# A change to a kernel

A Trainium2 kernel in raw Bass. Each change is traced through the code before it is run; then its result is given, and at the end why.

## The inputs

From the reference program:

~~~python
kernel_name = 'mk_adj_preln_d1_adj_r2_3d3795'
_drawn_inputs = setup_inputs
def setup_inputs(seed: int=0):
    np.random.seed(seed)
    _w = jnp.asarray
    def _rec_inputs():
        import jax
        import jax.numpy as jnp
        _gk = jax.random.key(seed)
        x = -1.394e-06 + 0.9999 * jax.random.normal(jax.random.fold_in(_gk, 1), (8192, 256), jnp.float32)
        _a = jax.random.bernoulli(jax.random.fold_in(_gk, 2), 0.000488281, (8192, 8192))
        _a = jnp.logical_or(_a, jnp.swapaxes(_a, -1, -2))
        _a = jnp.logical_or(_a, jnp.eye(8192, dtype=bool))
        adj = _a.astype(jnp.int32)
        return (x, adj)
    x, adj = _rec_inputs()
    def _L0_gnn_setup():
        import jax, jax.numpy as jnp
        import numpy as np
        N = 4096
        IN_F = 256
        OUT_F = 256
        ALPHA = 0.2
        NEG_BIG = -9000000000000000.0
        key = jax.random.key(seed)
        k1, k2, k3, k4 = jax.random.split(key, 4)
        adjacency = jax.random.randint(k1, (N, N), 0, 2, dtype=jnp.int32)
        features = jax.random.normal(k2, (N, IN_F), dtype=jnp.float32)
        W = jax.random.normal(k3, (IN_F, OUT_F), dtype=jnp.float32) * (1.0 / np.sqrt(IN_F))
        attn = jax.random.normal(k4, (2 * OUT_F, 1), dtype=jnp.float32) * 0.05
        return {'adjacency': adjacency, 'features': features, 'W': W, 'attn': attn}
    _L0_gnn_all = _L0_gnn_setup()
    _L0_gnn_in = {k: v for k, v in _L0_gnn_all.items() if k in ('W', 'attn')}
    del _L0_gnn_all
    return {'x': x, 'adj': adj, 'L0_gnn_W': _L0_gnn_in['W'], 'L0_gnn_attn': _L0_gnn_in['attn']}
def setup_inputs(seed=0):
    import zlib
    import numpy as np
    out = dict(_drawn_inputs(seed))
    spreads = {}
    factors = {}
    for name, (base, spread) in spreads.items():
        noise = np.random.default_rng([zlib.crc32(name.encode()), seed]).standard_normal(out[name].shape)
        drawn = base * np.exp(spread * noise) if base else spread * noise
        out[name] = jnp.asarray(drawn.astype(out[name].dtype))
    for name, factor in factors.items():
        out[name] = (out[name] * factor).astype(out[name].dtype)
    return out
~~~

## The kernel

This version passes the check below. Parts that the changes do not touch are left out, as marked.

~~~python
import concourse.bass as bass
from concourse import mybir
from contextlib import ExitStack
import math
FP32 = mybir.dt.float32
FP16 = mybir.dt.float16
FP8 = mybir.dt.float8e4
BF16 = mybir.dt.bfloat16
I32 = mybir.dt.int32
ALU = mybir.AluOpType
ACT = mybir.ActivationFunctionType
AX = mybir.AxisListType
PART = 128
SLOPE = 0.2
# ... lines 15 to 24 left out
NEWTON_STEPS = 3
def gat_kernel(nc, x, adj, W, attn, out):
    N, F = x.shape
    O = W.shape[1]
    TILES = N // PART
    GROUP = 8
    GROUPS = TILES // GROUP
    KC = F // PART
    HC = O + 2
    RING = 4
    ROWS = 4
    QUADS = TILES // ROWS
    WIDE = ROWS * PART
    PIECE = 512
    PIECES = N // PIECE
    BLOCKS = 2
    STAGES = TILES // BLOCKS
    PER_PIECE = PIECE // (BLOCKS * PART)
    VALUE_STEPS = 4
    LEAD = 2
    AHEAD = 4
    x_tiles = x.rearrange("(m p k) f -> p m (k f)", p=PART, k=ROWS)
# ... lines 47 to 49 left out
    CHUNK = 2048
# ... lines 51 to 56 left out
    with ctx:
        def sb(name, shape, dt):
            return ctx.enter_context(nc.sbuf_tensor(name, shape, dt))
        def sem(name):
            return ctx.enter_context(nc.semaphore(name))
        ident = sb("ident", [PART, PART], FP32)
        ident_bf = sb("ident_bf", [PART, PART], BF16)
        ones = sb("ones", [PART, PART], FP32)
        minus_half = sb("minus_half", [PART, 1], FP32)
        w_ext = sb("w_ext", [PART, KC, HC], FP32)
        s_all = sb("s_all", [PART, 2, TILES], FP32)
# ... lines 68 to 73 stand in the diff
        kept = sb("kept", [PART, 6], FP32)
        within = sb("within", [PART, 1], FP32)
        all_within = sb("all_within", [PART, 1], FP32)
        over_any = sb("over_any", [PART, 1], I32)
        w_sq = sb("w_sq", [PART, KC, O], FP32)
        ur_bias = sb("ur_bias", [PART, 1], FP32)
        rT = sb("rT", [TILES, PART], FP32)
        values = sb("values", [PART, TILES * (2 * O + 2)], FP16)
# ... lines 82 to 84 left out
        x_in = arena[:, :].rearrange("p (t f) -> p t f", t=TILES)
# ... lines 86 to 95 left out
        arena2 = sb("arena2", [PART, 2 * GROUP * (HC + O)], FP32)
        H = 2 * GROUP * HC
        h_buf = arena2[:, 0:H].rearrange("p (b t f) -> p b t f", b=2, t=GROUP)
        scaled_h = arena2[:, H:H + 2 * GROUP * O].rearrange("p (b t f) -> p b t f", b=2, t=GROUP)
        HALF = 2 * BLOCKS * WIDE
        Q = ROWS * O
        at = HALF
        acc_sb = arena2[:, at:at + ROWS * (O + 2)].rearrange("p (r f) -> p r f", r=ROWS)
        at += ROWS * (O + 2)
        y = arena2[:, at:at + Q]
        expm = arena2[:, at + Q:at + 2 * Q]
        x_plus = arena2[:, at + 2 * Q:at + 3 * Q]
        elu_neg = arena[:, ADJ + MASK + 2 * CUT:ADJ + MASK + 2 * CUT + Q]
        arena3 = sb("arena3", [PART, 2 * RING * F], FP32)
        feat = arena3[:, 0:RING * F].rearrange("p (b f) -> p b f", b=RING)
# ... lines 111 to 122 stand in the diff
        s2_bc = arena[:, 0:N]
        score = arena[:, N:2 * N]
        g_adj = arena2[:, 0:CHUNK].bitcast(I32)
# ... lines 126 to 129 left out
        s2T = sb("s2T", [TILES, PART], FP32)
        s1_cur = sb("s1_cur", [PART, 1], FP32)
        neg_max = sb("neg_max", [PART, 2], FP32)
        g_den = sb("g_den", [PART, 2], FP32)
        attn_bc = sb("attn_bc", [PART, 2, O], FP32)
        scratch = sb("scratch", [PART, O], FP32)
        stats = sb("stats", [PART, GROUP, 6], FP32)
# ... lines 137 to 144 left out
        ring = [ctx.enter_context(nc.psum_tensor(f"ring{i}", [PART, 512], FP32)) for i in range(RING)]
        acc = [ctx.enter_context(nc.psum_tensor(f"acc{i}", [PART, 512], FP32)) for i in range(ROWS)]
        ps_pairs = [ring[i][:, :].bitcast(BF16)[:, 0:WIDE] for i in range(RING)]
        ps_mask = [ring[i][:, 0:WIDE // 2].bitcast(FP8).rearrange("p (w two) -> p two w", two=BLOCKS)
                   for i in range(RING)]
# ... lines 150 to 161 stand in the diff
        feat_ready = sem("feat_ready")
        featT_done = sem("featT_done")
        featT_ready = sem("featT_ready")
        h_done = sem("h_done")
        h_ready = sem("h_ready")
        d_ready = sem("d_ready")
        value_step = sem("value_step")
# ... lines 169 to 174 stand in the diff
        sT_done = sem("sT_done")
        diag_ready = sem("diag_ready")
        glob_done = sem("glob_done")
        bias_ready = sem("bias_ready")
        rT_ready = sem("rT_ready")
        u_ready = sem("u_ready")
        r_stored = sem("r_stored")
        h_stored = [sem("h_stored0"), sem("h_stored1")]
        norms_done = sem("norms_done")
        norms_read = sem("norms_read")
        glob_read = sem("glob_read")
# ... lines 186 to 212 left out
        r_loaded = sem("r_loaded")
        r_ready = sem("r_ready")
# ... lines 215 to 221 left out
        acc_copied = [sem(f"acc_copied{r}") for r in range(ROWS)]
# ... lines 223 to 240 left out
        def in_general(eng, general):
            eng.wait_ge(over_ready, 1)
            with eng.If(eng.value_load(over_any[0:1, 0:1], min_val=0, max_val=1) != 0):
# ... lines 244 to 265 stand in the diff
                    sync.wait_ge(h_ready, (g + 1) * GROUP)
# ... lines 267 to 273 stand in the diff
                load_adj(0, e)
            store_h(GROUPS // 2 - 1)
            sync.wait_ge(rT_ready, 1)
            sync.dma_start(r_dram, rT[:, :]).then_inc(r_stored, 16)
# ... lines 278 to 285 stand in the diff
                        .then_inc(r_loaded, 16)
                for e in range(PIECES):
                    if e + RING < PIECES:
                        sync.wait_ge(mask_ready, 2 * (PIECES * q + e + 1))
                        load_adj(q, e + RING)
                    elif not last:
                        sync.wait_ge(mask_ready, 2 * (PIECES * q + e + 1))
                        load_adj(q + 1, e + RING - PIECES)
                    if e == 7:
# ... lines 295 to 300 left out
                        sync.dma_start(x_quad[:, :].rearrange("p (m f) -> p m f", m=1),
                                       x_tiles[:, bass.ds(q, 1), :]).then_inc(x_back, 16)
# ... lines 303 to 322 left out
            def general():
                for b in range(2):
                    sync.wait_ge(h_stored[b], 16 * (GROUPS // 2))
# ... lines 326 to 330 left out
                sync.dma_start(s2_bc, s2_row.to_broadcast([PART, N])).then_inc(g_s2_loaded, 16)
# ... lines 332 to 336 left out
        def _(pool):
            pool.memset(ones[:, :], 1.0).then_inc(const_ready, 1)
            pool.memset(ident[:, :], 0.0).then_inc(const_ready, 1)
            pool.wait_ge(const_ready, 2)
            pool.affine_select(out=ident[:, :], in_=ident[:, :], compare_op=ALU.not_equal, fill=1.0,
                               base=0, pattern=[[-1, PART]], channel_multiplier=1).then_inc(const_ready, 1)
            pool.wait_ge(const_ready, 3)
            pool.tensor_copy(ident_bf[:, :], ident[:, :]).then_inc(const_ready, 1)
# ... lines 345 to 350 stand in the diff
                                        value_hi[:, bass.ts(g, GROUP), 0:O], ALU.subtract) \
                    .then_inc(lo_cut, 1)
# ... lines 353 to 359 stand in the diff
                                            d_scaled[:, b, :].unsqueeze(2).to_broadcast([PART, GROUP, O]),
                                            ALU.mult).then_inc(scaled_ready, 1)
                    if not (first and b == 0):
                        cut_lo(g - 1, 1 - b)
            rounds(pool, GROUPS // 2, two_groups)
            cut_lo(GROUPS - 1, 1)
            with pool.Fori(0, QUADS - 1) as q:
                pool.wait_ge(pos_ready, q + 1)
                pool.wait_ge(x_back, 16 * q + 16)
                nc.gpsimd.tensor_tensor(x_plus, pos_part[:, :], x_quad[:, :], ALU.add).then_inc(xp_ready, 1)
                pool.wait_ge(expm_ready, q + 1)
                pool.nop(nofuse=True)
                nc.gpsimd.tensor_scalar(elu_neg, expm, -1.0, 1.0, ALU.add, ALU.mult).then_inc(elu_ready, 1)
# ... lines 373 to 377 left out
        def _(act):
            LAG = 3
            def h_out(g, b, i, first, pair_no):
                act.wait_ge(h_done, g * GROUP + i + 1)
                if i == 0 and not first:
                    act.wait_ge(scaled_ready, g - 1)
                    act.wait_ge(value_step, (g - 1) * VALUE_STEPS)
                    act.wait_ge(h_stored[b], 16 * pair_no)
                nc.scalar.activation(h_buf[:, b, i, :], ps_h[i % RING], ACT.Copy).then_inc(h_ready, 1)
            def make_d(g, b):
                act.wait_ge(h_ready, (g + 1) * GROUP)
                nc.scalar.activation(d_col[:, b, :], h_buf[:, b, :, O + 1], ACT.Exp, scale=SLOPE) \
                    .then_inc(d_ready, 1)
            def cut_hi(g, b):
                act.wait_ge(scaled_ready, g + 1)
                nc.scalar.activation(value_hi[:, bass.ts(g, GROUP), 0:O], scaled_h[:, b, :, :], ACT.Copy) \
                    .then_inc(hi_cut, 1)
            def two_groups(k, first, last):
                for b in range(2):
                    g = 2 * k + b
                    start = first and b == 0
                    for i in range(GROUP):
# ... lines 400 to 403 left out
                        nc.scalar.activation(feat[:, i % RING, :], x_in[:, g * GROUP + i, :], ACT.Relu,
                                             bias=shift[:, b, i:i + 1], scale=rstd[:, b, i:i + 1]) \
# ... lines 406 to 408 left out
                        elif not start:
                            h_out(g - 1, 1 - b, i - LAG + GROUP, first, k)
                        if i == LAG - 1 and not start:
                            make_d(g - 1, 1 - b)
                        if i == 7 and not start:
                            cut_hi(g - 1, 1 - b)
                    if last and b == 1:
                        for i in range(GROUP - LAG, GROUP):
# ... lines 417 to 428 stand in the diff
                    act.wait_ge(pT_done, PER_PIECE * (PIECES * q + e - RING + 1))
                act.nop(nofuse=True)
                rows = slice(half * ROWS // 2, (half + 1) * ROWS // 2)
                nc.scalar.activation(mask[:, e % RING, rows, :], adj_in[:, e % RING, rows, :], ACT.Sign,
# ... lines 433 to 442 stand in the diff
                else:
                    act.wait_ge(stage_summed, STAGES * q + STAGES)
                nc.scalar.activation(acc_sb[:, r, :], acc[r][:, 0:O + 2], ACT.Copy) \
                    .then_inc(acc_copied[r], 1)
            def rows_y(q):
                act.wait_ge(rden_ready, q + 1)
                for r in range(ROWS):
                    last = nc.scalar.activation(y[:, r * O:(r + 1) * O], acc_sb[:, r, 0:O], ACT.Copy,
                                                scale=den[:, 1, r:r + 1])
                last.then_inc(y_ready, 1)
            def elu_exp(q, last=False):
                act.wait_ge(y_ready, q + 1)
                nc.scalar.activation(neg_part[:, :], y, ACT.Relu, scale=-1.0).then_inc(neg_ready, 1)
                act.wait_ge(neg_ready, q + 1)
                nc.scalar.activation(expm, neg_part[:, :], ACT.Exp, scale=-1.0).then_inc(expm_ready, 1)
                if not last:
                    nc.scalar.activation(pos_part[:, :], y, ACT.Relu).then_inc(pos_ready, 1)
            def quad(q, first, last):
                for c in range(STAGES):
                    s = STAGES * q + c
                    act.wait_ge(p_ready, s + 1)
                    if not (first and c < RING):
# ... lines 465 to 470 stand in the diff
                    if c == 5 and not first:
                        rows_y(q - 1)
                    e = c // PER_PIECE + RING - 1
                    if e < PIECES:
                        make_mask(q, e, c % PER_PIECE, first)
                    elif not last:
                        make_mask(q + 1, e - PIECES, c % PER_PIECE, False)
                    if c == 11 and not first:
                        elu_exp(q - 1)
            rounds(act, QUADS, quad)
            for r in range(ROWS):
# ... lines 482 to 484 left out
            def general():
                with act.Fori(0, TILES) as t:
                    act.wait_ge(g_max_ready, t + 1)
# ... lines 488 to 494 stand in the diff
                        .then_inc(g_expm_ready, 1)
            in_general(act, general)
        @block.vector
        def _(dve):
            NORM = GROUP + 4 + 3 * NEWTON_STEPS
            def measure(g, b, k, i):
                if i == 0:
                    dve.wait_ge(x_loaded[b], 16 * k + 16)
                nc.vector.bn_stats(stats[:, i, :], x_in[:, g * GROUP + i, :]).then_inc(norm_step, 1)
            def normalise(g, b, part, has_before):
                done = g * NORM
                if part == 0:
                    dve.wait_ge(norm_step, done + GROUP)
                    dve.nop(nofuse=True)
                    for i in range(GROUP):
                        last = nc.vector.bn_aggr(mean_var[:, i, :], stats[:, i, :])
                    last.then_inc(norm_step, 1)
                    dve.wait_ge(norm_step, done + GROUP + 1)
                    nc.vector.tensor_scalar(var_eps[:, :], mean_var[:, :, 1], LN_EPS, None, ALU.add) \
                        .then_inc(norm_step, 1)
                    dve.wait_ge(norm_step, done + GROUP + 2)
                    nc.vector.tensor_scalar(seed[:, :], var_eps[:, :].bitcast(I32), 1, None,
                                            ALU.logical_shift_right).then_inc(norm_step, 1)
                    dve.wait_ge(norm_step, done + GROUP + 3)
                    if has_before:
                        dve.wait_ge(feat_ready, (g - 1) * GROUP)
                    nc.vector.tensor_scalar(rstd[:, b, :].bitcast(I32), seed[:, :], -1.0, RSQRT_SEED,
                                            ALU.mult, ALU.add).then_inc(norm_step, 1)
                    return
                n = done + GROUP + 4 + 3 * (part - 1)
                dve.wait_ge(norm_step, n)
                nc.vector.tensor_tensor(newton[:, :], rstd[:, b, :], rstd[:, b, :], ALU.mult) \
                    .then_inc(norm_step, 1)
                dve.wait_ge(norm_step, n + 1)
                nc.vector.scalar_tensor_tensor(out=newton[:, :], in0=newton[:, :], scalar=-0.5,
                                               in1=var_eps[:, :], op0=ALU.mult, op1=ALU.mult) \
                    .then_inc(norm_step, 1)
                dve.wait_ge(norm_step, n + 2)
                nc.vector.scalar_tensor_tensor(out=rstd[:, b, :], in0=newton[:, :], scalar=1.5,
                                               in1=rstd[:, b, :], op0=ALU.add, op1=ALU.mult) \
                    .then_inc(norm_step, 1)
                if part == NEWTON_STEPS:
                    dve.wait_ge(norm_step, n + 3)
                    nc.vector.scalar_tensor_tensor(out=shift[:, b, :], in0=mean_var[:, :, 0], scalar=-1.0,
# ... lines 539 to 552 stand in the diff
                nc.vector.tensor_tensor(value_hi[:, bass.ts(g, GROUP), O + 1], d_scaled[:, b, :],
                                        value_hi[:, bass.ts(g, GROUP), O], ALU.subtract) \
                    .then_inc(value_step, 1)
            def two_groups(k, first, last):
                for b in range(2):
                    g = 2 * k + b
                    start = first and b == 0
                    ahead = not (last and b == 1)
                    for i in range(GROUP):
# ... lines 562 to 565 left out
                        if start and i == RING - 1:
# ... lines 567 to 569 left out
                            nc.vector.tensor_reduce(ext[:, 4:5], ps_norm, op=ALU.min, axis=AX.X) \
# ... lines 571 to 573 left out
                        if i < 4 and ahead:
                            measure(g + 1, 1 - b, k + b, 2 * i)
                            measure(g + 1, 1 - b, k + b, 2 * i + 1)
                        if 4 <= i <= 4 + NEWTON_STEPS and ahead:
# ... lines 578 to 583 stand in the diff
                for a in range(2):
                    if n:
                        dve.wait_ge(wa_step, n)
                    nc.vector.scalar_tensor_tensor(out=scratch[:, :], in0=w_ext[:, k, 0:O], scalar=1.0,
                                                   in1=attn_bc[:, a, :], op0=ALU.mult, op1=ALU.mult,
# ... lines 589 to 620 stand in the diff
                    nc.vector.tensor_scalar(kept[:, i:i + 1], glob[:, i:i + 1], limit, None, ALU.is_le) \
                        .then_inc(over_step, 1)
                for i, a, b, op in ((2, 2, 0, ALU.subtract), (5, 1, 0, ALU.add)):
                    nc.vector.tensor_tensor(kept[:, i:i + 1], glob[:, a:a + 1], glob[:, b:b + 1], op) \
# ... lines 625 to 632 left out
            def decide():
# ... lines 634 to 640 left out
                nc.vector.tensor_scalar(all_within[:, :], den[:, 0, 1:2], within[:, 0:1], None, ALU.mult) \
                    .then_inc(within_ready, 1)
                dve.wait_ge(within_summed, 1)
                nc.vector.tensor_scalar(over_any[:, :], ps_within, float(PART), None, ALU.is_lt) \
                    .then_inc(over_ready, 1)
# ... lines 646 to 655 stand in the diff
                    dve.wait_ge(lo_ready, s - RING + 1)
                dve.nop(nofuse=True)
                for j in range(BLOCKS):
                    part = slice(j * WIDE, (j + 1) * WIDE)
                    last = nc.vector.scalar_tensor_tensor(
                        out=pT[c % RING][:, part], in0=r_bc[:, :], scalar=u_col[:, c * BLOCKS + j:c * BLOCKS + j + 1],
                        in1=ps_mask[c % RING][:, j, :], op0=ALU.max, op1=ALU.mult)
                last.then_inc(p_ready, 1)
            def cut_p(q, c):
                dve.wait_ge(hi_ready, STAGES * q + c + 1)
# ... lines 666 to 678 left out
            def quad(q, first, last):
                for c in range(STAGES):
                    if c + LEAD < STAGES:
                        weigh(q, c + LEAD, first)
                    elif not last:
                        weigh(q + 1, c + LEAD - STAGES, False)
                    cut_p(q, c)
                    if not first:
# ... lines 687 to 694 stand in the diff
            decide()
            dve.wait_ge(y_ready, QUADS)
            dve.wait_ge(x_back, 16 * QUADS)
            dve.wait_ge(out_ready, QUADS - 1)
            nc.vector.scalar_tensor_tensor(out=x_plus, in0=y, scalar=0.0, in1=x_quad[:, :],
# ... lines 700 to 705 left out
            def general():
                STEPS = 3 * CHUNKS + 1
                def scores(t, c):
                    done = t * STEPS + 3 * c + 1
                    dve.wait_ge(g_step, done)
# ... lines 711 to 714 left out
                    part = slice(c * CHUNK, (c + 1) * CHUNK)
                    nc.vector.tensor_scalar(raw, s2_bc[:, part], s1_cur[:, 0:1], None, ALU.add) \
                        .then_inc(g_step, 1)
                    dve.wait_ge(g_step, done + 1)
                    nc.vector.scalar_tensor_tensor(out=leaky, in0=raw, scalar=SLOPE, in1=raw,
                                                   op0=ALU.mult, op1=ALU.max).then_inc(g_step, 1)
                    dve.wait_ge(g_step, done + 2)
# ... lines 722 to 726 left out
                nc.vector.tensor_copy(s2T[:, :], ring[0][0:TILES, 0:PART]).then_inc(g_s2T_ready, 1)
                dve.wait_ge(g_s2_loaded, 16)
                with dve.Fori(0, TILES) as t:
                    nc.vector.tensor_copy(s1_cur[:, :], s_all[:, 0, bass.ds(t, 1)]).then_inc(g_step, 1)
# ... lines 731 to 738 left out
                    for n in range(FOUR):
                        dve.wait_ge(g_wT_done, FOUR * t + n + 1)
                        if n >= 2:
                            dve.wait_ge(g_summed, FOUR * t + n - 1)
                        nc.vector.tensor_copy(wT[:, n % 2, :], ring[n % 2][:, :]).then_inc(g_wT_ready, 1)
                    dve.wait_ge(g_w_ready, t + 1)
# ... lines 745 to 755 stand in the diff
                    dve.wait_ge(g_expm_ready, t + 1)
                    nc.vector.scalar_tensor_tensor(out=out_quad[:, 0:O], in0=neg_part[:, O:2 * O],
                                                   scalar=-1.0, in1=x_quad[:, F:2 * F],
# ... lines 759 to 762 left out
        def _(pe):
            def transpose_feat(g, i, start):
# ... lines 765 to 768 left out
                for k in range(KC):
                    last = nc.tensor.transpose(ps_feat[i % RING][:, k * PART:(k + 1) * PART],
                                               feat[:, i % RING, k * PART:(k + 1) * PART], ident[:, :])
                last.then_inc(featT_done, 1)
            def h_product(g, i, start):
                n = g * GROUP + i
                pe.wait_ge(featT_ready, n + 1)
                if not (start and i < RING):
                    pe.wait_ge(h_ready, n - RING + 1)
                for k in range(KC):
                    last = nc.tensor.matmul(ps_h[i % RING], featT[:, i % RING, k * PART:(k + 1) * PART],
                                            w_ext[:, k, :], start=(k == 0), stop=(k == KC - 1))
                last.then_inc(h_done, 1)
            def two_groups(k, first, last):
                for b in range(2):
                    g = 2 * k + b
# ... lines 785 to 790 stand in the diff
                            h_product(g - 1, GROUP - 1, False)
# ... lines 792 to 808 stand in the diff
                    pe.wait_ge(mask_ready, 2 * (PIECES * q + c // PER_PIECE + 1))
                if not (start and c < RING):
                    pe.wait_ge(p_ready, s - RING + 1)
                for r in range(ROWS):
                    last = nc.tensor.transpose(ps_pairs[c % RING][:, r * PART:(r + 1) * PART],
                                               mask_pairs[:, c // PER_PIECE % RING, r, c % PER_PIECE, :],
                                               ident_bf[:, :])
                last.then_inc(pT_done, 1)
            def add_hi(c, j, r):
# ... lines 818 to 820 left out
                nc.tensor.matmul(acc[r][:, 0:O], w, value_lo[:, node, :], start=False, stop=False)
            def add_lo(c, j, r):
                node = c * BLOCKS + j
                w = pT_lo[:, c % RING, j * WIDE + r * PART:j * WIDE + (r + 1) * PART]
                return nc.tensor.matmul(acc[r][:, 0:O + 1], w, value_hi[:, node, 0:O + 1],
                                        start=False, stop=(node == TILES - 1))
            def quad(q, first, last):
# ... lines 828 to 835 stand in the diff
                                pe.wait_ge(acc_copied[r], q)
                            for j in range(BLOCKS):
                                add_hi(c, j, r)
                    if c + AHEAD < STAGES:
                        transpose_mask(q, c + AHEAD, first)
                    elif not last:
                        transpose_mask(q + 1, c + AHEAD - STAGES, False)
# ... lines 843 to 848 left out
                    else:
                        for r in range(ROWS):
                            for j in range(BLOCKS):
                                add_hi(c, j, r)
                            for j in range(BLOCKS):
# ... lines 854 to 864 stand in the diff
            nc.tensor.matmul(ps_within, ones[:, :], all_within[:, :], start=True, stop=True) \
                .then_inc(within_summed, 1)
            def general():
                pe.wait_ge(g_h_loaded, 16)
                nc.tensor.transpose(ring[0][0:TILES, 0:PART], s_all[:, 1, :], ident[:, :]) \
                    .then_inc(g_s2T_done, 1)
                def transpose_w(t, n):
                    if n >= 2:
                        pe.wait_ge(g_wT_ready, FOUR * t + n - 1)
                    for j in range(4):
                        at = (4 * n + j) * PART
                        last = nc.tensor.transpose(ring[n % 2][:, j * PART:(j + 1) * PART],
                                                   score[:, at:at + PART], ident[:, :])
                    last.then_inc(g_wT_done, 1)
                with pe.Fori(0, TILES) as t:
                    pe.wait_ge(g_w_ready, t + 1)
                    transpose_w(t, 0)
                    for n in range(FOUR):
# ... lines 883 to 885 left out
                        for j in range(4):
                            node = 4 * n + j
                            last = nc.tensor.matmul(acc[0][:, 0:O], wT[:, n % 2, j * PART:(j + 1) * PART],
                                                    h_all[:, node, :], start=(node == 0),
                                                    stop=(node == TILES - 1))
                        last.then_inc(g_summed, 1)
# ... lines 892 to 909 left out
~~~

## The check

Each version is built for the chip and then run in the instruction-level simulator with its race detector on. The run must end, and the outputs must be finite and agree with the reference within bounds. A version can fail by a data race, a semaphore race, a deadlock, NaN or inf, wrong values, a read of memory that it has not written, or a refusal by the build. The simulator fills memory that was never written with NaN and refuses most reads of bytes that still belong to an earlier tile. The race detector takes semaphore waits and drains, with what follows from them, as order. Queue order serves between TensorE's matmuls and transposes, except in the row-tile case below; on another engine it does not order a compute instruction's write after an earlier compute instruction's read, whatever the distance. It also counts as data races, when nothing orders them, two engines on one PSUM bank and 32-partition quadrant, reads included; two matmuls from different row tiles of one tiling mode into one bank and quadrant; and two Pool instructions in which different Q7 cores both read or both write the same 16 partitions, the cores being counted from each operand's start partition. A wait on an engine's compute instruction covers its earlier compute instructions. Most reads of SBUF or PSUM bytes last written under another tensor's name are refused, padding included.

## Change 1, to the kernel above

~~~diff
--- before.py
+++ after.py
@@ -68,6 +68,7 @@
         u_col = sb("u_col", [PART, TILES], FP32)
         EXT = 5
         ext = sb("ext", [PART, EXT], FP32)
+        top = sb("top", [1, 1], FP32)
         row_max = sb("row_max", [EXT, 1], FP32)
         row_diag = sb("row_diag", [EXT, EXT], FP32)
         glob = sb("glob", [PART, EXT], FP32)
@@ -111,12 +112,13 @@
         featT = arena3[:, RING * F:2 * RING * F].rearrange("p (b f) -> p b f", b=RING)
         pT = [half[:, i * BLOCKS * WIDE:(i + 1) * BLOCKS * WIDE] for half in (arena2, arena3) for i in range(2)]
         r_in = sb("r_in", [PART, WIDE], FP32)
+        s1_diag = r_in[:, :].rearrange("p (r n) -> p r n", r=ROWS)
         r_bc = sb("r_bc", [PART, WIDE], FP32)
         x_quad = sb("x_quad", [PART, Q], FP32)
         pos_part = sb("pos_part", [PART, Q], FP32)
         neg_part = sb("neg_part", [PART, Q], FP32)
         out_quad = sb("out_quad", [PART, Q], FP32)
-        mean_part = sb("mean_part", [PART, Q], FP32)
+        g_y = sb("g_y", [PART, Q], FP32)
         den = sb("den", [PART, 2, ROWS], FP32)
         least_den = sb("least_den", [PART, ROWS], FP32)
         h_all = values[:, 0:TILES * 2 * O].bitcast(FP32).rearrange("p (t f) -> p t f", t=TILES)
@@ -150,12 +152,13 @@
         ps_feat = [ring[i][:, 0:F] for i in range(RING)]
         ps_h = [acc[i][:, 0:HC] for i in range(RING)]
         ps_norm = ring[RING - 1][:, F:F + O]
-        ps_ext = ring[0]
+        ps_top, ps_s, ps_s1, ps_ext = acc
         ps_within = ring[0][:, 0:1]
-        ps_s = ring[1]
         w_loaded = sem("w_loaded")
         const_ready = sem("const_ready")
+        w_sq_ready = sem("w_sq_ready")
         wa_step = sem("wa_step")
+        x_first = sem("x_first")
         x_loaded = [sem("x_loaded0"), sem("x_loaded1")]
         norm_step = sem("norm_step")
         norm_ready = sem("norm_ready")
@@ -169,6 +172,12 @@
         scaled_ready = sem("scaled_ready")
         hi_cut = sem("hi_cut")
         lo_cut = sem("lo_cut")
+        top_ready = sem("top_ready")
+        topT_done = sem("topT_done")
+        top_row_ready = sem("top_row_ready")
+        top_done = sem("top_done")
+        s1_diag_ready = sem("s1_diag_ready")
+        s1_done = sem("s1_done")
         ext_ready = sem("ext_ready")
         ext_step = sem("ext_step")
         extT_done = sem("extT_done")
@@ -244,22 +253,22 @@
                 general()
         @block.sync
         def _(sync):
-            def load_x(k, first, last):
-                for b in range(2):
-                    if not first:
-                        sync.wait_ge(x_loaded[b], 16 * k)
-                    sync.dma_start(x_in[:, bass.ts(2 * k + b, GROUP), :]
-                                   .rearrange("p (m k) f -> p m (k f)", k=ROWS),
-                                   x_tiles[:, bass.ts(2 * k + b, GROUP // ROWS), :]).then_inc(x_loaded[b], 16)
+            def load_x(k, b):
+                sync.dma_start(x_in[:, bass.ts(2 * k + b, GROUP), :]
+                               .rearrange("p (m k) f -> p m (k f)", k=ROWS),
+                               x_tiles[:, bass.ts(2 * k + b, GROUP // ROWS), :]).then_inc(x_loaded[b], 16)
             def load_adj(q, e):
                 sync.dma_start(adj_in[:, e % RING, :, :],
                                adj_tiles[:, bass.ds(q, 1), :, e * PIECE:(e + 1) * PIECE]
                                .rearrange("p m k c -> p (m k) c")) \
                     .then_inc(adj_loaded[e % RING], 16)
+            sync.dma_start(x_in[:, 0:ROWS, :].rearrange("p k f -> p (k f)"), x_tiles[:, 0, :]).then_inc(x_first, 16)
+            sync.dma_start(x_in[:, ROWS:GROUP, :].rearrange("p k f -> p (k f)"), x_tiles[:, 1, :]) \
+                .then_inc(x_loaded[0], 16)
             for k in range(KC):
                 sync.dma_start(w_ext[:, k, 0:O], W[k * PART:(k + 1) * PART, :]).then_inc(w_loaded, 16)
             sync.dma_start(attn_bc[:, :, :], attn_rows.to_broadcast([PART, 2, O])).then_inc(w_loaded, 16)
-            load_x(0, True, False)
+            load_x(0, 1)
             def store_h(k):
                 for b in range(2):
                     g = 2 * k + b
@@ -267,7 +276,9 @@
                     sync.dma_start(h_dram[:, bass.ts(g, GROUP), :], h_buf[:, b, :, 0:O]) \
                         .then_inc(h_stored[b], 16)
             with sync.Fori(1, GROUPS // 2) as k:
-                load_x(k, False, False)
+                for b in range(2):
+                    sync.wait_ge(x_loaded[b], 16 * k)
+                    load_x(k, b)
                 store_h(k - 1)
             sync.wait_ge(feat_ready, TILES // 2)
             for e in range(RING):
@@ -278,8 +289,6 @@
             sync.wait_ge(r_stored, 16)
             r_rows = r_dram.rearrange("(q r) p -> q (r p)", r=ROWS)
             def quad(q, first, last):
-                if first:
-                    sync.dma_start(r_in[:, :], r_rows[0:1, :].to_broadcast([PART, WIDE])).then_inc(r_loaded, 16)
                 if not last:
                     sync.wait_ge(r_ready, q + 1)
                     sync.dma_start(r_in[:, :], r_rows[bass.ds(q + 1, 1), :].to_broadcast([PART, WIDE])) \
@@ -345,6 +354,9 @@
             pool.memset(minus_half[:, :], -0.5).then_inc(const_ready, 1)
             pool.memset(least_den[:, :], 1.0).then_inc(least_ready, 1)
             pool.memset(out_quad[:, :], 0.0).then_inc(out_stored, 16)
+            pool.wait_ge(w_loaded, 16 * (KC + 1))
+            nc.gpsimd.tensor_tensor(w_sq[:, :, :], w_ext[:, :, 0:O], w_ext[:, :, 0:O], ALU.mult) \
+                .then_inc(w_sq_ready, 1)
             def cut_lo(g, b):
                 pool.wait_ge(hi_cut, g + 1)
                 nc.gpsimd.tensor_tensor(value_lo[:, bass.ts(g, GROUP), :], scaled_h[:, b, :, :],
@@ -353,7 +365,7 @@
             def two_groups(k, first, last):
                 for b in range(2):
                     g = 2 * k + b
-                    pool.wait_ge(value_step, g * VALUE_STEPS + 1)
+                    pool.wait_ge(value_step, g * VALUE_STEPS + 2)
                     if not first:
                         pool.wait_ge(lo_cut, g - 1)
                     nc.gpsimd.tensor_tensor(scaled_h[:, b, :, :], h_buf[:, b, :, 0:O],
@@ -417,12 +429,6 @@
                             h_out(g, b, i, first, k)
                         make_d(g, b)
             rounds(act, GROUPS // 2, two_groups)
-            act.wait_ge(bias_ready, 1)
-            act.wait_ge(sT_done, 1)
-            nc.scalar.activation(rT[:, :], ps_s[0:TILES, 0:PART], ACT.Exp, bias=ur_bias[0:TILES, 0:1],
-                                 scale=SLOPE - 1.0).then_inc(rT_ready, 1)
-            nc.scalar.activation(u_col[:, :], s_all[:, 1, :], ACT.Exp, bias=ur_bias[:, 0:1],
-                                 scale=1.0 - SLOPE).then_inc(u_ready, 1)
             def make_mask(q, e, half, start):
                 act.wait_ge(adj_loaded[e % RING], 16 * (PIECES // RING) * q + 16 * (e // RING) + 16)
                 if not (start and e < RING):
@@ -433,10 +439,19 @@
                                      bias=minus_half[:, 0:1], saturate=False) \
                     .then_inc(mask_ready, 1)
             act.wait_ge(const_ready, 5)
-            for e in range(RING - 1):
-                for half in range(2):
-                    make_mask(0, e, half, True)
-            cut_hi(GROUPS - 1, 1)
+            for half in range(2):
+                make_mask(0, 0, half, True)
+            act.wait_ge(s1_done, 1)
+            act.wait_ge(bias_ready, 1)
+            nc.scalar.activation(r_bc[:, :], ps_s1[:, 0:WIDE], ACT.Exp, bias=ur_bias[:, 0:1],
+                                 scale=SLOPE - 1.0).then_inc(r_ready, 1)
+            nc.scalar.activation(u_col[:, :], s_all[:, 1, :], ACT.Exp, bias=ur_bias[:, 0:1],
+                                 scale=1.0 - SLOPE).then_inc(u_ready, 1)
+            act.wait_ge(sT_done, 1)
+            nc.scalar.activation(rT[:, :], ps_s[0:TILES, 0:PART], ACT.Exp, bias=ur_bias[0:TILES, 0:1],
+                                 scale=SLOPE - 1.0).then_inc(rT_ready, 1)
+            for half in range(2):
+                make_mask(0, 1, half, True)
             def copy_acc(q, r):
                 if r < ROWS - 1:
                     act.wait_ge(row_summed, (ROWS - 1) * q + r + 1)
@@ -465,6 +480,11 @@
                         act.wait_ge(stage_summed, s - RING + 1)
                     nc.scalar.activation(pT_hi[:, c % RING, :], pT[c % RING], ACT.Relu) \
                         .then_inc(hi_ready, 1)
+                    if c == 0 and first:
+                        for half in range(2):
+                            make_mask(0, 2, half, True)
+                    if c == 3 and first:
+                        cut_hi(GROUPS - 1, 1)
                     if c == 1 and not first:
                         for r in range(ROWS):
                             copy_acc(q - 1, r)
@@ -488,7 +508,7 @@
                     nc.scalar.activation(score, score, ACT.Exp, bias=neg_max[:, 1:2],
                                          accum_out=g_den[:, 0:1]).then_inc(g_w_ready, 1)
                     act.wait_ge(g_y_ready, t + 1)
-                    nc.scalar.activation(neg_part[:, 0:O], mean_part[:, 0:O], ACT.Relu, scale=-1.0) \
+                    nc.scalar.activation(neg_part[:, 0:O], g_y[:, 0:O], ACT.Relu, scale=-1.0) \
                         .then_inc(g_neg_ready, 1)
                     act.wait_ge(g_neg_ready, t + 1)
                     nc.scalar.activation(neg_part[:, O:2 * O], neg_part[:, 0:O], ACT.Exp, scale=-1.0) \
@@ -539,14 +559,16 @@
                                                    in1=rstd[:, b, :], op0=ALU.mult, op1=ALU.mult) \
                         .then_inc(norm_ready, 1)
             def keep_scores(g, b):
+                dve.wait_ge(h_ready, (g + 1) * GROUP)
+                nc.vector.tensor_copy(s_all[:, :, bass.ts(g, GROUP)],
+                                      h_buf[:, b, :, O:O + 2].rearrange("p t s -> p s t")) \
+                    .then_inc(value_step, 1)
+            def keep_d(g, b):
                 done = g * VALUE_STEPS
                 dve.wait_ge(d_ready, g + 1)
                 nc.vector.tensor_scalar(d_scaled[:, b, :], d_col[:, b, :], VALUE_SCALE, None, ALU.mult) \
                     .then_inc(value_step, 1)
-                nc.vector.tensor_copy(s_all[:, :, bass.ts(g, GROUP)],
-                                      h_buf[:, b, :, O:O + 2].rearrange("p t s -> p s t")) \
-                    .then_inc(value_step, 1)
-                dve.wait_ge(value_step, done + 1)
+                dve.wait_ge(value_step, done + 2)
                 nc.vector.tensor_copy(value_hi[:, bass.ts(g, GROUP), O], d_scaled[:, b, :]) \
                     .then_inc(value_step, 1)
                 dve.wait_ge(value_step, done + 3)
@@ -578,6 +600,14 @@
                             normalise(g + 1, 1 - b, i - 4, not start)
                         if i == 3 and not start:
                             keep_scores(g - 1, 1 - b)
+                            keep_d(g - 1, 1 - b)
+            dve.wait_ge(x_first, 16)
+            for i in range(GROUP):
+                if i == ROWS:
+                    dve.wait_ge(x_loaded[0], 16)
+                nc.vector.bn_stats(stats[:, i, :], x_in[:, i, :]).then_inc(norm_step, 1)
+            for part in range(NEWTON_STEPS + 1):
+                normalise(0, 0, part, False)
             dve.wait_ge(w_loaded, 16 * (KC + 1))
             n = 0
             for k in range(KC):
@@ -589,32 +619,34 @@
                                                    accum_out=w_ext[:, k, O + a:O + a + 1]) \
                         .then_inc(wa_step, 1)
                     n += 1
-            nc.vector.tensor_tensor(w_sq[:, :, :], w_ext[:, :, 0:O], w_ext[:, :, 0:O], ALU.mult) \
-                .then_inc(wa_step, 1)
-            for i in range(GROUP):
-                measure(0, 0, 0, i)
-            for part in range(NEWTON_STEPS + 1):
-                normalise(0, 0, part, False)
             rounds(dve, GROUPS // 2, two_groups)
+            nc.vector.tensor_tensor(s1_diag, ident[:, :].unsqueeze(1).to_broadcast([PART, ROWS, PART]),
+                                    s_all[:, 0, 0:ROWS].unsqueeze(2).to_broadcast([PART, ROWS, PART]),
+                                    ALU.mult).then_inc(s1_diag_ready, 1)
             keep_scores(GROUPS - 1, 1)
-            dve.wait_ge(value_step, GROUPS * VALUE_STEPS)
-            nc.vector.tensor_reduce(ext[:, 0:1], s_all[:, 1, :], op=ALU.max, axis=AX.X).then_inc(ext_step, 1)
+            dve.wait_ge(value_step, (GROUPS - 1) * VALUE_STEPS + 1)
+            nc.vector.tensor_reduce(ext[:, 0:1], s_all[:, 1, :], op=ALU.max, axis=AX.X).then_inc(top_ready, 1)
             nc.vector.tensor_reduce(ext[:, 1:2], s_all[:, 1, :], op=ALU.min, axis=AX.X).then_inc(ext_step, 1)
             nc.vector.tensor_reduce(ext[:, 2:3], s_all[:, 0, :], op=ALU.min, axis=AX.X).then_inc(ext_step, 1)
+            dve.wait_ge(topT_done, 1)
+            nc.vector.tensor_reduce(top[:, :], ps_top[0:1, 0:PART], op=ALU.max, axis=AX.X) \
+                .then_inc(top_row_ready, 1)
             dve.wait_ge(norms_read, 2)
             nc.vector.tensor_scalar(ext[:, 4:5], ext[:, 4:5], -1.0, None, ALU.mult).then_inc(ext_step, 1)
-            dve.wait_ge(ext_step, 4)
+            dve.wait_ge(ext_step, 3)
             nc.vector.tensor_scalar(ext[:, 1:3], ext[:, 1:3], -1.0, None, ALU.mult).then_inc(ext_ready, 1)
-            dve.wait_ge(extT_done, 1)
-            nc.vector.tensor_reduce(row_max[:, :], ps_ext[0:EXT, 0:PART], op=ALU.max, axis=AX.X) \
-                .then_inc(ext_step, 1)
-            dve.wait_ge(ext_step, 5)
-            nc.vector.tensor_scalar(row_diag[:, :], ident[0:EXT, 0:EXT], row_max[:, 0:1], None, ALU.mult) \
-                .then_inc(diag_ready, 1)
-            dve.wait_ge(glob_done, 1)
-            nc.vector.tensor_scalar(ur_bias[:, :], ps_ext[:, PART:PART + 1], SLOPE - 1.0,
+            dve.wait_ge(top_done, 1)
+            nc.vector.tensor_scalar(ur_bias[:, :], ps_top[:, PART:PART + 1], SLOPE - 1.0,
                                     math.log(WEIGHT_SCALE), ALU.mult, ALU.add).then_inc(bias_ready, 1)
-            nc.vector.tensor_copy(glob[:, :], ps_ext[:, PART:PART + EXT]).then_inc(glob_read, 1)
+            def spread_extremes():
+                dve.wait_ge(extT_done, 1)
+                nc.vector.tensor_reduce(row_max[:, :], ps_ext[0:EXT, 0:PART], op=ALU.max, axis=AX.X) \
+                    .then_inc(ext_step, 1)
+                dve.wait_ge(ext_step, 4)
+                nc.vector.tensor_scalar(row_diag[:, :], ident[0:EXT, 0:EXT], row_max[:, 0:1], None, ALU.mult) \
+                    .then_inc(diag_ready, 1)
+                dve.wait_ge(glob_done, 1)
+                nc.vector.tensor_copy(glob[:, :], ps_ext[:, PART:PART + EXT]).then_inc(glob_read, 1)
             def find_limits():
                 dve.wait_ge(glob_read, 1)
                 for i, limit in ((0, S2_LIMIT), (1, S2_LIMIT), (3, NORM_LIMIT), (4, -NORM_LEAST)):
@@ -646,10 +678,10 @@
             def weigh(q, c, start):
                 s = STAGES * q + c
                 if c == 0:
-                    dve.wait_ge(r_loaded, 16 * q + 16)
                     if not start:
+                        dve.wait_ge(r_loaded, 16 * q)
                         dve.wait_ge(p_ready, s)
-                    nc.vector.tensor_copy(r_bc[:, :], r_in[:, :]).then_inc(r_ready, 1)
+                        nc.vector.tensor_copy(r_bc[:, :], r_in[:, :]).then_inc(r_ready, 1)
                     dve.wait_ge(r_ready, q + 1)
                 dve.wait_ge(pT_done, s + 1)
                 if not (start and c < RING):
@@ -687,8 +719,11 @@
                         if c == 3:
                             denominators(q - 1)
             dve.wait_ge(u_ready, 1)
-            for c in range(LEAD):
+            weigh(0, 0, True)
+            spread_extremes()
+            for c in range(1, LEAD):
                 weigh(0, c, True)
+            keep_d(GROUPS - 1, 1)
             find_limits()
             rounds(dve, QUADS, quad)
             denominators(QUADS - 1)
@@ -745,11 +780,11 @@
                     nc.vector.reciprocal(g_den[:, 1:2], g_den[:, 0:1]).then_inc(g_rden_ready, 1)
                     dve.wait_ge(g_rden_ready, t + 1)
                     dve.wait_ge(g_summed, FOUR * t + FOUR)
-                    nc.vector.tensor_scalar(mean_part[:, 0:O], acc[0][:, 0:O], g_den[:, 1:2], None,
+                    nc.vector.tensor_scalar(g_y[:, 0:O], acc[0][:, 0:O], g_den[:, 1:2], None,
                                             ALU.mult).then_inc(g_y_ready, 1)
                     dve.wait_ge(g_y_ready, t + 1)
                     dve.wait_ge(g_x_loaded, 16 * t + 16)
-                    nc.vector.scalar_tensor_tensor(out=x_quad[:, F:2 * F], in0=mean_part[:, 0:O],
+                    nc.vector.scalar_tensor_tensor(out=x_quad[:, F:2 * F], in0=g_y[:, 0:O],
                                                    scalar=0.0, in1=x_quad[:, 0:F],
                                                    op0=ALU.max, op1=ALU.add).then_inc(g_xp_ready, 1)
                     dve.wait_ge(g_xp_ready, t + 1)
@@ -785,6 +820,8 @@
                     start = first and b == 0
                     for i in range(GROUP):
                         transpose_feat(g, i, start)
+                        if start and i == 1:
+                            pe.wait_ge(wa_step, 2 * KC)
                         if i > 0:
                             h_product(g, i - 1, start)
                         elif not start:
@@ -792,17 +829,11 @@
                     if last and b == 1:
                         h_product(g, GROUP - 1, False)
             pe.wait_ge(const_ready, 4)
-            pe.wait_ge(wa_step, 2 * KC + 1)
+            pe.wait_ge(w_sq_ready, 1)
             for k in range(KC):
                 last = nc.tensor.matmul(ps_norm, ones[:, :], w_sq[:, k, :], start=(k == 0), stop=(k == KC - 1))
             last.then_inc(norms_done, 1)
             rounds(pe, GROUPS // 2, two_groups)
-            pe.wait_ge(ext_ready, 1)
-            nc.tensor.transpose(ps_ext[0:EXT, 0:PART], ext[:, :], ident[:, :]).then_inc(extT_done, 1)
-            nc.tensor.transpose(ps_s[0:TILES, 0:PART], s_all[:, 0, :], ident[:, :]).then_inc(sT_done, 1)
-            pe.wait_ge(diag_ready, 1)
-            nc.tensor.matmul(ps_ext[:, PART:PART + EXT], ones[0:EXT, :], row_diag[:, :],
-                             start=True, stop=True).then_inc(glob_done, 1)
             def transpose_mask(q, c, start):
                 s = STAGES * q + c
                 if c % PER_PIECE == 0:
@@ -828,8 +859,8 @@
                 for c in range(STAGES):
                     s = STAGES * q + c
                     pe.wait_ge(hi_ready, s + 1)
-                    if first and c == STAGES - GROUP // BLOCKS:
-                        pe.wait_ge(lo_cut, GROUPS)
+                    if first and c * BLOCKS % GROUP == 0:
+                        pe.wait_ge(lo_cut, c * BLOCKS // GROUP + 1)
                     if c < STAGES - 1:
                         for r in range(ROWS):
                             if c == 0 and not first:
@@ -854,11 +885,25 @@
                                 end = add_lo(c, j, r)
                             end.then_inc(row_summed if r < ROWS - 1 else stage_summed, 1)
             pe.wait_ge(h_ready, TILES)
+            pe.wait_ge(s1_diag_ready, 1)
+            nc.tensor.matmul(ps_s1[:, 0:WIDE], ones[:, :], r_in[:, :], start=True, stop=True).then_inc(s1_done, 1)
+            pe.wait_ge(top_ready, 1)
+            nc.tensor.transpose(ps_top[0:1, 0:PART], ext[:, 0:1], ident[:, :]).then_inc(topT_done, 1)
+            pe.wait_ge(top_row_ready, 1)
+            nc.tensor.matmul(ps_top[:, PART:PART + 1], ones[0:1, :], top[:, :], start=True, stop=True) \
+                .then_inc(top_done, 1)
+            nc.tensor.transpose(ps_s[0:TILES, 0:PART], s_all[:, 0, :], ident[:, :]).then_inc(sT_done, 1)
+            for c in range(PER_PIECE):
+                transpose_mask(0, c, True)
+            pe.wait_ge(ext_ready, 1)
+            nc.tensor.transpose(ps_ext[0:EXT, 0:PART], ext[:, :], ident[:, :]).then_inc(extT_done, 1)
+            pe.wait_ge(diag_ready, 1)
+            nc.tensor.matmul(ps_ext[:, PART:PART + EXT], ones[0:EXT, :], row_diag[:, :],
+                             start=True, stop=True).then_inc(glob_done, 1)
+            for c in range(PER_PIECE, AHEAD):
+                transpose_mask(0, c, True)
             pe.wait_ge(rT_ready, 1)
             pe.wait_ge(glob_read, 1)
-            for c in range(AHEAD):
-                transpose_mask(0, c, True)
-            pe.wait_ge(lo_cut, GROUPS - 1)
             rounds(pe, QUADS, quad)
             pe.wait_ge(p_ready, QUADS * STAGES)
             pe.wait_ge(within_ready, 1)
~~~

### Trace

1. Hunks in order.
 - New `top` [1,1]. `s1_diag` is a view of `r_in`. `mean_part` becomes `g_y`.
 - `ps_top, ps_s, ps_s1, ps_ext = acc` (formerly ring[0], ring[1]).
 - New semaphores `w_sq_ready`, `x_first`, and the `top*`/`s1*` set.
 - Sync: the first x load is split, and the first `r_in` load in `quad` goes.
 - Pool: gains `w_sq`, and its `value_step` wait becomes +2.
 - ACT: `r_bc` is written from `ps_s1`; `rT`, masks and `cut_hi(7)` move.
 - DVE: `keep_scores`/`keep_d` split; statistics come first; `s1_diag`, `top`, `spread_extremes` are new; `weigh` loses the first `r_loaded` wait.
 - PE: waits `wa_step` at i==1, does its new products before the masks, and waits `lo_cut` per group.

2. Sizes: TILES=64, GROUPS=8, QUADS=16, STAGES=32, PIECES=16, PER_PIECE=2. SBUF grows by one tiny tensor, so no sum is needed.

3. x loads. `x_first` covers tiles 0-3 and `x_loaded[0]`=16 covers 4-7. DVE waits for each before its `bn_stats`. `measure(1, 1, 0, ...)` waits `x_loaded[1]`≥16. Sync at k=1 waits 16 on each, at k=3 waits 48. The counts hold, and `norm_step` keeps 8+4+9 per group.

4. `w_sq` on Pool: it reads columns 0:O after `w_loaded` 48, while DVE's `accum_out` writes columns O, O+1, so the bytes are disjoint. PE's norm product waits `w_sq_ready`. `h_product(0,0)` reads all of `w_ext` after `wa_step` 4 (2*KC). Closed.

5. Is `value_step` still right? For group g, `keep_scores` makes 4g+1, then `keep_d` makes 4g+2 (d_scaled), +3, +4. Pool needs d_scaled and waits 4g+2. `keep_d` waits done+2 and done+3 on its own. For g=7, `keep_scores` gives 29 and the max reduction waits 29. The numbers agree.

6. `s1_diag`: at [p,r,n] it holds ident[p,n]*s1[p,r]. The product with ones gives column r*128+n = s1[n,r], the layout of `r_rows[0]`. Its width is 512 fp32, one bank (acc[2]). DVE read `s_all` tile columns 0-3 long after group 0's copy; later `value_step` waits order that. `ident` reaches DVE through PE's `const_ready` wait and the `h_ready` chain. PE waits `s1_diag_ready` before reading `r_in` under that same tensor's name.

7. Banks. PE waits `h_ready` 64, so ACT has read every `ps_h`. acc[0]: transpose, DVE reduce, `top_row_ready`, product, DVE reads after `top_done`. The first add into acc[0] comes after PE waits `glob_read`, an instruction later on DVE. acc[1] and acc[2]: ACT's reads precede `rT_ready`, which PE waits for. acc[3]: `glob_read`. No bank is shared unordered. A K=1 product with `start=True` in acc[0] clears only bits, as the Trainium skill (PSUM) states; the transposed row has been consumed already.

8. `ext_step`: columns 1, 2 and 4 give 3, then `row_max` gives 4. The waits are 3 and 4. Column 0 has its own `top_ready`.

9. Is there a cycle? ACT makes mask piece 0, then waits `s1_done`. PE gives `s1_done` early, then waits `top_ready`, which DVE supplies. PE transposes stages 0 and 1 (mask_ready 2) before `ext_ready`. DVE's `weigh(0,0)` needs `pT_done` 1 and `r_ready` 1, both available. `spread_extremes` meets PE's `diag_ready`. Stages 2 and 3 need mask_ready 4, which ACT gives after `rT`. ACT's `cut_hi(7)` at c==3 waits `scaled_ready` 8, Pool waits `value_step` 30, and `keep_d(7)` runs before `rounds`. PE waits `lo_cut` 8 only at c=28. Nothing waits round.

10. `value_hi` columns O and O+1 of group 7 are not written by the instructions that `lo_cut` counts. But `keep_d(7)` precedes `weigh(0,2)`, whose `p_ready` leads through ACT's `hi_ready` to PE at stage 2. Ordered well before stage 28.

11. `r_ready`: ACT's first increment is waited for by DVE before DVE makes the second. Sync reloads `r_in` after `r_ready` 1, and ACT gave that after `s1_done`. `r_loaded` at q=1 is 16. These counts hold.

12. What else did the removed `r_loaded` wait close? `pT[0]` is `arena2[:, 0:1024]` and `pT[1]` is 1024:2048. `h_buf` with b=0 is `arena2[:, 0:2064]`. So `weigh(0,0)` overwrites h of group 6. Readers of that region: Pool's `scaled_h` for g=6, which is closed by ACT's `cut_hi(6)` wait on `scaled_ready` 7 and then `u_ready`; `make_d(6)` on ACT, also before `u_ready`; DVE's `keep_scores(6)`, closed by `value_step`; and the DMA of `store_h(3)`, `sync.dma_start(h_dram[...], h_buf[:, b, :, 0:O]).then_inc(h_stored[b], 16)`.

13. Who waits for that last DMA before `weigh(0,0)`? Its value is `h_stored[0]` = 64. ACT's `h_out` waits `16 * pair_no`, at most 48. `general()` waits 64, but far later. Formerly DVE waited `r_loaded` 16: sync issued `store_h(3)`, then the `r_dram` store, waited `r_stored`, then loaded `r_in`. So the first `weigh` ran behind two later DMAs of the same queue. The Trainium skill on DMA says completion is not FIFO per issuing engine, so how far that ordered the store is the check's matter; it was nevertheless the only chain from it to DVE.

14. Now DVE reaches `weigh(0,0)` by `u_ready` and `r_ready` (ACT), `top_done` and `pT_done` (PE). ACT's inputs from sync are `adj_loaded` and `h_stored` at most 48, for DMAs issued before `store_h(3)`. PE waits for nothing from sync here. `weigh(0,0)` and `weigh(0,1)` are in full view, and neither has an `h_stored` wait. The left-out DVE lines ahead of them lie inside the group loop, before group 7's store can be issued. The DMA's read of columns 0:2064 and DVE's write of 0:1024 are therefore unordered.

15. Weighing: counts, banks, values and liveness trace clean. The dropped first `r_loaded` wait leaves the group 6 store of `h_buf` unordered against the first `pT` write, on every schedule as far as waits go. The forecast is a data race; the remaining doubt is how strictly the check takes the reads of a DMA still in flight.

Verdict before the run: it fails with a data race (chance of passing: 23 in 100).

### Result

The version failed with a data race.

~~~text
RaceCondition: Single-core race (core 0)
WRITE(arena2) without proper synchronization with prior op READ(arena2) that updates h_stored0 to 64, but this WRITE only waited on h_stored0 >= 48. The prior op is SDMA packets on HWDGE queue of SP (qSPDynamicHW) engines 0,1,2,3,4,5,6,7,8,9,10,11,12,13,14,15 (#22 on engine 0).
Prior Instruction I-135 :  SP DMACopy wait:S[h_ready]>=56 out=[dt.float32@h_all_set+12288:[[16384, 128], [256, 8], [1, 256]]] in=[dt.float32@arena2_set:[[8224, 128], [258, 8], [1, 256]]] queue=qSPDynamicHW mode=Copy oob_is_err=True cce_op=AluOpType.bypass single_packet=False ant_dge_precooked=True  update:S[h_stored0]+=16
Current Instruction I-2856 : DVE TensorScalarPtr out=[dt.float32@arena2_set:[[8224, 128], [1, 512]]] in=[dt.float32@r_bc_set:[[512, 128], [1, 512]], dt.float32@u_col_set:[[64, 128], [1, 1]], dt.float8e4@ring0_set:[[2048, 128], [2, 512]]] op0=AluOpType.max reverse0=False op1=AluOpType.mult reverse1=False apply_transpose=False is_tensor_scalar_addr=False is_scalar_tensor_tensor=True is_tensor_tensor_scan=False negate_second_output=False 
~~~

## Trying a fix

Steps 12 to 14 found this fault: I-135 is the `store_h(3)` read bringing `h_stored0` to 64, and I-2856 is the first `pT[0]` write, whose known wait is only 48. DVE needs 64 before `weigh(0, 0, True)`; one wait there also covers `pT[1]`.

~~~diff
--- before.py
+++ after.py
@@ -720,4 +720,5 @@
                             denominators(q - 1)
             dve.wait_ge(u_ready, 1)
+            dve.wait_ge(h_stored[0], 16 * (GROUPS // 2))
             weigh(0, 0, True)
             spread_extremes()
~~~

Four stores of 16 make 64, the final count, so no later increment can race the wait. Sync issues that store before it waits for `rT_ready`, so no cycle arises. The store of `h_buf` with b=1 overlaps `acc_sb` and `y`, written only in quad 1, after `r_loaded` 16 of a later load on the same queue. The remaining risk is a second fault hidden behind this one. Chance of passing: 85 in 100.

The patched version passed the check.

The run confirms that the named race is gone and that no other fault was behind it in the check; the patched version was not run on a chip. The patch cures the fault and gives up the overlap of the first `weigh` with that store. The forecast's "written only in quad 1" is false: `acc_sb` and `y` are first written then and again in later quads. `expm`, from column 4104, overlaps half 1 too.

## Why change 1 failed

The deciding rule comes from the message and the Trainium skill's DMA page: completion of a DMA is known by its full semaphore count. Before the change, the awaited load of `r_in` came later on the queue. Within one ring, a later packet's write comes after an earlier packet's read. The load filled 128 partitions and so ran on all 16 engines, the same ones that the message names for the store, so `r_loaded` 16 ordered the store's read too. A chip could store weights into `h_dram` if the DMA were late (not run); the printed names suggest only the `general` path reads it back.

The trace in hindsight. The forecast was right, and by the real cause. Step 12 decided it by asking what the removed `r_loaded` wait had also protected; steps 13 and 14 found the missing count. One reason in step 14 does not hold, though its conclusion does. It set aside the left-out DVE lines in the group loop because they come before group 7's store can be issued, but the racing store is group 6's, which waits only for `h_ready` 56 and can be issued while that loop is still in group 7. The message settles the point: no left-out line supplies the full count. The closing doubt, whether the check treats an in-flight DMA's read strictly, is settled: it does. Step 13's doubt about completion order does not touch the earlier chain, which rested on reads before later writes within a ring. The patched version passed with one added wait on `h_stored[0]`.

To carry over. When a change removes a wait, list everything that the wait had also ordered, earlier DMAs included. For each buffer that such a DMA reads, check that the next write into it is still ordered after that read. A wait for the DMA's own full count does this, and so does any other chain that implies the read is over, such as the full count of a later DMA whose writes follow the read on every ring that the earlier one uses.
